# A change to a kernel

A Trainium2 kernel in raw Bass. Each change is traced through the code before it is run; then its result is given, and at the end why.

## The inputs

From the reference program:

~~~python
kernel_name = 'mk_flamingo_gated_d1_seqx_r4_d9e327'
~~~

The reference program's inputs, by name, type and shape:

~~~text
x: float32 [16, 512, 256]
ctx_512: float32 [16, 64, 128]
g_xattn: float32 [1]
g_ffn: float32 [1]
L0_xattn_Wk: float32 [256, 256]
L0_xattn_bk: float32 [256]
L0_xattn_Wq: float32 [256, 256]
L0_xattn_bq: float32 [256]
L0_xattn_Wv: float32 [256, 256]
L0_xattn_bv: float32 [256]
L0_xattn_Wck: float32 [128, 256]
L0_xattn_bck: float32 [256]
L0_xattn_Wcq: float32 [256, 256]
L0_xattn_bcq: float32 [256]
L0_xattn_Wcv: float32 [128, 256]
L0_xattn_bcv: float32 [256]
L0_xattn_Wp: float32 [256, 256]
L0_xattn_bp: float32 [256]
L0_ffn_router_w: float32 [256, 16]
L0_ffn_router_bias: float32 [16]
L0_ffn_expert_gate_w: float32 [15, 256, 128]
L0_ffn_expert_up_w: float32 [15, 256, 128]
L0_ffn_expert_down_w: float32 [15, 128, 256]
L0_ffn_conv_w: float32 [128, 256, 3]
L0_ffn_shared_up_w: float32 [256, 128]
L0_ffn_shared_down_w: float32 [128, 256]
~~~

## The kernel

This version passes the check below. Parts that the changes do not touch are left out, as marked.

~~~python
from contextlib import ExitStack
import concourse.bass as bass
from concourse import mybir
ALU = mybir.AluOpType
ACT = mybir.ActivationFunctionType
F32 = mybir.dt.float32
BF16 = mybir.dt.bfloat16
I32 = mybir.dt.int32
U32 = mybir.dt.uint32
AX = mybir.AxisListType.X
P = 128
HEAD_GROUP = 4
BIG = 1.0e30
EPS = 1e-5
PARTS = {
    "pro": (False, False, True), "first": (False, True, True), "mid": (True, True, True),
    "last": (True, True, False), "post": (True, False, False),
}
class Events:
# ... lines 20 to 23 left out
    def start(self, kind, b):
        n = {k: len(self.names(k)) for k in PARTS}
        if kind == "pro":
            return self.credit
        if kind == "first":
            return self.credit + n["pro"]
        if kind == "mid":
            return self.credit + n["pro"] + n["first"] + (b - 1) * n["mid"]
        end = self.credit + n["pro"] + n["first"] + (self.last_batch - 1) * n["mid"]
        return end if kind == "last" else end + n["last"]
    def upto(self, kind, b, name):
        return self.start(kind, b) + self.names(kind).index(name) + 1
    def slot(self, kind, name, ring):
        before = self.start(kind, 1) - self.credit
        return (before + self.names(kind).index(name)) % ring
ROUTE_UNITS = {(0, 12): ("rT", 0), (0, 13): ("rT", 1), (0, 14): ("rT", 2), (0, 15): ("rT", 3), (0, 17): ("rl",), (1, 9): ("rk",)}
ROUTE_STEPS = {(0, 0): "stats", (0, 2): "aggregate", (0, 10): "normalise", (0, 18): "max", (0, 19): "shift", (0, 22): "sum",
               (1, 0): "invert", (1, 1): "probs", (1, 2): "top", (1, 3): "index", (1, 4): "as float",
# ... lines 42 to 50 stand in the diff
    H, D = 16, C // 16
    E, N = router_w.shape[1], B * T
    KC, QT = C // P, T // P
    HU = H // KC
    ALLC = 3 * T + TC
    Q0, CQ0, K0, KC0 = 0, T, 2 * T, 3 * T
    STACK, MROWS = 6 * D, 3
    SCALE = 1.0 / D ** 0.5
    RING = 3
# ... lines 60 to 62 left out
    PT_SLOT = {n: i for i, n in enumerate(GROUP[2:])}
# ... lines 64 to 71 left out
    def scalar_units(kind):
        prev, cur, nxt = PARTS[kind]
        out = []
        for c in range(KC):
            if nxt and c == 0:
                out += [("xT", t) for t in range(QT)]
            if nxt:
# ... lines 79 to 90 left out
    def vector_units(kind):
        prev, cur, nxt = PARTS[kind]
# ... lines 93 to 105 left out
        if nxt:
# ... lines 107 to 109 left out
        out += slots(1, ("sm", 0), nxt, prev)
        if cur:
            out += [("tU", 1, 0, "x"), ("tU", 1, 0, "s")]
        if nxt:
            out += [("sm", 0, k) for k in range(SM_MID, NSM)]
        return out
    def of_current(names):
        return lambda kind: names if PARTS[kind][1] else []
    def of_next(names):
        return lambda kind: names if PARTS[kind][2] else []
    LB = B - 1
# ... lines 121 to 124 left out
    YADD = Events(lambda kind: ([(1, 1)] if PARTS[kind][0] else []) + ([(0, 0), (0, 1), (1, 0)] if PARTS[kind][1] else []),
                  LB, credit=4)
    SPLIT = Events(of_next([0, 1]), LB)
    MSPLIT = Events(of_current([0, 1]), LB)
    LN = Events(of_next([0]), LB)
    scr = nc.dram_tensor("qk_scratch", (KC, 3, P, ALLC), BF16, kind="Internal").ap()
    mscr = nc.dram_tensor("max_scratch", (KC, 3, HU * 2 * T), BF16, kind="Internal").ap()
    with ExitStack() as st:
        def sb(name, shape, dt=F32):
            return st.enter_context(nc.sbuf_tensor(name, shape, dt))
# ... lines 135 to 164 left out
        q32 = sb("q32", [P, ALLC])
        parts = sb("parts", [P, 3, ALLC], BF16)
# ... lines 167 to 185 left out
        before, ones = sb("before", [P, P], BF16), sb("ones", [P, P], BF16)
# ... lines 187 to 202 left out
        raw = {n: pt[0][:, i, :].rearrange("p (k c) -> p k c", k=KC) for i, n in enumerate(("q", "cq", "k"))}
        raw_ck = pt[0][:, 3, 0:C]
        passed = sem("passed")
        weights_in = sem("weights_in")
# ... lines 207 to 219 left out
        split_done = sem("split_done")
        h_ready = sem("h_ready")
        r_ready = sem("r_ready")
        m_ready = sem("m_ready")
# ... lines 224 to 248 left out
        def over_batches(eng, body):
            body("pro", 0)
            body("first", 0)
# ... lines 252 to 256 left out
        def _(sp):
# ... lines 258 to 264 left out
            def write_parts(kind, b, c):
                sp.wait_ge(split_done, SPLIT.upto(kind, b, c))
                if kind != "pro":
                    sp.wait_ge(stack_in[c], (b + 1) * 7 * 16)
                sp.dma_start(scr[c].rearrange("s p t -> p s t"), parts[:, :, :]).then_inc(scr_written, 16)
            def read_stack(kind, b, c):
                sp.wait_ge(scr_written, 16 * SPLIT.upto(kind, b, c))
# ... lines 272 to 275 left out
                at = 0
                for n in (3, 2, 1):
                    sp.dma_start(stack[c][at:at + n * D, :, 0:K0], rows[0:n * D, :, 0:K0]).then_inc(stack_in[c], 16)
                    at += n * D
                at = 0
                for first, n in ((0, 2), (0, 2), (0, 1), (2, 1)):
                    sp.dma_start(stack[c][at:at + n * D, :, K0:ALLC],
                                 rows[first * D:(first + n) * D, :, K0:ALLC]).then_inc(stack_in[c], 16)
                    at += n * D
# ... lines 285 to 292 left out
            wnat = {"q": W["Wq"], "cq": W["Wcq"], "k": W["Wk"]}
            for n, w in wnat.items():
                sp.dma_start(raw[n], w.rearrange("(k p) c -> p k c", p=P)).then_inc(weights_in, 16)
            sp.dma_start(raw_ck, W["Wck"]).then_inc(weights_in, 16)
            sp.dma_start(wv[:, :, :], W["Wv"].rearrange("(k p) c -> p k c", p=P)).then_inc(weights_in, 16)
            sp.dma_start(wcv[:, :], W["Wcv"]).then_inc(weights_in, 16)
            for i, n in enumerate(("bq", "bcq", "bk", "bck")):
                sp.dma_start(bias_rows[2 * i:2 * i + 2, :], W[n].rearrange("(c p) -> c p", p=P)).then_inc(weights_in, 16)
            for c in range(KC):
                for t in range(QT):
                    sp.dma_start(bv[:, c, t, :], W["bv"][c * P:(c + 1) * P].partition_broadcast(P)).then_inc(weights_in, 16)
            sp.dma_start(bcv[:, :], W["bcv"].partition_broadcast(P)).then_inc(weights_in, 16)
            sp.dma_start(bpg[:, :], W["bp"].partition_broadcast(P)).then_inc(weights_in, 16)
            sp.dma_start(gate[:, :], g_xattn.partition_broadcast(P)).then_inc(weights_in, 16)
            sp.dma_start(wp[:, :, :], W["Wp"].rearrange("(k p) c -> p k c", p=P)).then_inc(weights_in, 16)
# ... lines 308 to 314 left out
            def body(kind, b, two_ahead=True):
                prev, cur, nxt = PARTS[kind]
                if cur:
                    max_rows(kind, b, 0)
                if nxt and two_ahead:
                    sp.wait_ge(xn_ready, LN.upto(kind, b, 0))
                    load_x(1 if kind == "pro" else b + 2)
                elif nxt:
                    sp.wait_ge(xn_ready, LN.upto(kind, b, 0))
                    load_x(B - 1)
                if nxt and two_ahead:
                    sp.wait_ge(scalar_filled, SU.upto(kind, b, ("xT", QT - 1)))
# ... lines 327 to 330 left out
                if nxt:
# ... lines 332 to 344 left out
                if nxt:
# ... lines 346 to 348 left out
            body("first", 0)
            with sp.Fori(1, B - 2) as b:
                body("mid", b)
            body("mid", B - 2, two_ahead=False)
# ... lines 353 to 355 left out
        def _(pool):
# ... lines 357 to 394 left out
            def scatter(b, i):
# ... lines 396 to 398 left out
                pool.indirect_dma_start(
                    out=lists[:, :], out_offset=bass.IndirectOffsetOnAxis(ap=slot[:, i:i + 1], axis=0),
                    in_=tokens[:, i % QT:i % QT + 1], in_offset=None).then_inc(scattered, 16)
            def rstd_of(n):
                pool.wait_ge(mv_ready, n)
                pool.sem_inc(passed, 1)
                pool.tensor_scalar(rstd[:, :], mv[:, :, 1], EPS, None, ALU.add).then_inc(rstd_step, 1)
                pool.wait_ge(rstd_step, n)
                pool.tensor_tensor(rstd[:, :], rstd[:, :], half[:, :], ALU.pow).then_inc(rstd_ready, 1)
            def split_max(kind, b, c):
# ... lines 409 to 414 left out
                h, m, l = (mparts[:, :, i, :] for i in range(3))
                pool.tensor_copy(h, src).then_inc(msplit_step, 1)
                pool.wait_ge(msplit_step, 3 * n - 2)
                pool.tensor_tensor(mres[:, :, :], src, h, ALU.subtract).then_inc(msplit_step, 1)
                pool.wait_ge(msplit_step, 3 * n - 1)
                pool.sem_inc(passed, 1)
                pool.tensor_copy(m, mres[:, :, :]).then_inc(msplit_step, 1)
                pool.wait_ge(msplit_step, 3 * n)
# ... lines 423 to 428 stand in the diff
                    if name[0] == "X":
                        continue
                    s = PT_SLOT[name]
                    pool.wait_ge(scalar_drained, SU.upto(kind, b, ("st", c, len(GROUP) * g + k)))
                    pool.sem_inc(passed, 1)
                    if name[0] == "A":
                        v, pat = pt[g][:, s, 0:P], [[1, P]]
                    else:
# ... lines 437 to 446 left out
            def body(kind, b):
                prev, cur, nxt = PARTS[kind]
                for c in range(KC):
                    if cur:
                        split_max(kind, b, c)
                    if kind == "pro" and c == 0:
                        rstd_of(1)
                    if prev and c == 0:
                        add_cross(kind, b, 1, 1)
                        pool.wait_ge(xr_in, b * 16)
                        for t in range(QT):
                            last = pool.tensor_tensor(xr[:, t, :], xr[:, t, :], bpg[:, :], ALU.add)
                        last.then_inc(xres_ready, 1)
                    if cur and c == 1:
                        add_cross(kind, b, 0, 1)
                    if prev and c == 0:
# ... lines 463 to 469 stand in the diff
                        add_cross(kind, b, c, 0)
                    elif prev:
                        for g in range(2):
                            for i in SCATTERS.get((c, g), ()):
                                scatter(b, i)
            pool.wait_ge(setup_vec, 7)
            pool.wait_ge(y_added, 4)
            pool.wait_ge(route_vec, 6)
# ... lines 478 to 483 left out
        def _(act):
            act.wait_ge(weights_in, 16 * NW)
# ... lines 486 to 491 left out
            def transposed(kind, b):
                for t in range(QT):
                    act.wait_ge(scalar_filled, SU.upto(kind, b, ("xT", t)))
                    ps = bank(kind, ("xT", t))
# ... lines 496 to 499 left out
            def projected(kind, b, c):
                n = SPLIT.upto(kind, b, c)
                if n > 1 if kind == "pro" else True:
                    act.wait_ge(split_done, n - 1)
                for i, (at, w) in enumerate(((Q0, T), (CQ0, T), (K0, T), (KC0, TC))):
                    act.wait_ge(scalar_filled, SU.upto(kind, b, ("proj", c, i)))
                    act.activation(q32[:, at:at + w], bank(kind, ("proj", c, i))[:, 0:w], ACT.Identity,
                                   bias=bias[:, 2 * i + c:2 * i + c + 1]).then_inc(scalar_drained, 1)
            def split_part(kind, b, c, part, quarter):
                n = SPLIT.upto(kind, b, c)
                if quarter == 0 and part == 0:
# ... lines 511 to 513 left out
                if part == 1:
                    act.wait_ge(r_ready, 4 * n - 3 + quarter)
                cols = slice(quarter * ALLC // 4, (quarter + 1) * ALLC // 4)
                act.activation(parts[:, part, cols], q32[:, cols], ACT.Copy).then_inc(m_ready if part else h_ready, 1)
            def unnormalised(kind, b, w, c, g):
# ... lines 519 to 522 left out
                elif PARTS[kind][0]:
# ... lines 524 to 536 left out
            def body(kind, b):
                prev, cur, nxt = PARTS[kind]
                for c in range(KC):
                    if nxt and c == 0:
                        transposed(kind, b)
                    if nxt:
                        projected(kind, b, c)
                    if cur:
                        for k in range(NST):
                            exponentials(kind, b, c, k)
                            for part, first in enumerate((SPLIT_H, SPLIT_M)):
                                if nxt and k in range(first, first + 8, 2):
                                    split_part(kind, b, c, part, (k - first) // 2)
# ... lines 550 to 556 left out
                    elif nxt:
                        for part in range(2):
                            for quarter in range(4):
                                split_part(kind, b, c, part, quarter)
# ... lines 561 to 564 left out
        def _(dve):
            dve.memset(zeros[:, :], 0).then_inc(route_vec, 1)
            dve.wait_ge(weights_in, 16 * NW)
            for i, n in enumerate(("q", "cq", "k")):
# ... lines 569 to 575 left out
            dve.tensor_scalar(wp[:, :, :], wp[:, :, :], gate[:, 0:1], None, ALU.mult).then_inc(setup_vec, 1)
            dve.tensor_scalar(bpg[:, :], bpg[:, :], gate[:, 0:1], None, ALU.mult).then_inc(y_added, 4)
# ... lines 578 to 609 left out
            def ln_apply(n):
                dve.wait_ge(rstd_ready, n)
                for t in range(QT):
                    last = dve.tensor_scalar(xn[:, t, :], xt[:, t, :], mv[:, t, 0:1], rstd[:, t:t + 1],
                                             ALU.subtract, ALU.mult)
# ... lines 615 to 631 left out
            def link(ins):
                chained[0] += 1
                ins.then_inc(route_step, 1)
            def linked(b):
                dve.wait_ge(route_step, (b - 1) * CHAIN + chained[0])
            def route_step_of(kind, b, what):
# ... lines 638 to 650 left out
                elif what == "normalise":
                    dve.wait_ge(rstd2_ready, b)
                    for t in range(QT):
                        last = dve.tensor_scalar(xn2[:, t, :], xr[:, t, :], mv2[:, t, 0:1], rstd2[:, t:t + 1],
                                                 ALU.subtract, ALU.mult)
# ... lines 656 to 668 left out
                elif what == "shift":
                    linked(b)
                    dve.tensor_tensor(logit[:, :, :], logit[:, :, :], m4[:, :].unsqueeze(2).to_broadcast(bc),
                                      ALU.subtract).then_inc(logits_shifted, 1)
# ... lines 673 to 678 left out
                elif what == "probs":
                    linked(b)
                    link(dve.tensor_tensor(prob[:, :, :], prob[:, :, :], z4[:, :].unsqueeze(2).to_broadcast(bc), ALU.mult))
# ... lines 682 to 693 left out
                elif what == "as float":
# ... lines 695 to 704 left out
                elif what == "both":
                    linked(b)
                    dve.tensor_tensor(both[:, :, :], hot[0][:, :, :], hot[1][:, :, :], ALU.add).then_inc(hot_ready, 1)
                    dve.tensor_scalar(wid2[:, :, :], topf[:, :, :], float(E - 1), gate2[:, 0:1], ALU.is_equal, ALU.mult)
                    link(dve.reciprocal(s4[:, :], s4[:, :]))
                elif what == "weigh":
                    linked(b)
                    link(dve.tensor_tensor(w2[:, :, :], top[:, :, 0:2], s4[:, :].unsqueeze(2).to_broadcast([P, QT, 2]),
                                           ALU.mult))
# ... lines 714 to 720 left out
                elif what == "identity":
                    linked(b)
                    link(dve.tensor_tensor(wid2[:, :, :], w2[:, :, :], wid2[:, :, :], ALU.mult))
                elif what == "weights":
                    linked(b)
                    link(dve.tensor_reduce(keep["identity"][:, bass.ds((b - 1) * QT, QT)], wid2[:, :, :], axis=AX,
                                           op=ALU.add))
                    link(dve.scalar_tensor_tensor(out=keep["weight"][:, bass.ds((b - 1) * QT, QT), :], in0=w2[:, :, :],
                                                  scalar=gate2[:, 0:1], in1=wid2[:, :, :], op0=ALU.mult,
                                                  op1=ALU.subtract))
                elif what == "at":
                    dve.wait_ge(vector_drained, VU.upto(kind, b, ("rk",)))
                    for k in range(2):
                        link(dve.tensor_tensor(hot[k][:, :, :], hot[k][:, :, :], place[:, :, :], ALU.mult))
                elif what == "slots":
                    linked(b)
                    for k in range(2):
                        last = dve.tensor_reduce(slotf[:, k, :], hot[k][:, :, :], axis=AX, op=ALU.add)
                    link(last)
                    dve.wait_ge(scattered, 16 * (2 * QT * b - 2))
                    link(dve.tensor_copy(tokens[:, :], tok[:, :]))
                    assert chained[0] == CHAIN, chained
                else:
                    linked(b)
# ... lines 745 to 761 stand in the diff
                        ln_stats(LN.upto(kind, b, 0) + 1)
                    if PARTS[kind][2] and (c, k) == LN_ROWS:
                        dve.wait_ge(scalar_filled, SU.upto(kind, b, ("xT", QT - 1)))
# ... lines 765 to 773 stand in the diff
                                route_step_of(kind, b, table[c, k])
            def maxima(kind, b, c, ks):
                for k in ks:
                    what, qt, h, n = MAXU[k]
                    ps = filled(kind, b, ("sm", c, k))
                    if what == "cross":
                        src, dst = ps[:, :].rearrange("p (h t) -> p h t", t=TC), nmax[c][:, qt, :, 1]
                    else:
# ... lines 782 to 788 left out
            def normalise(kind, b, c, g):
                n = 2 * YADD.upto(kind, b, (c, g)) - 2 * YADD.credit
                h = HU * c + HEAD_GROUP * g
                for w, dst in (("x", yc[g][:, :, :, :]), ("s", y[:, :, h:h + HEAD_GROUP, :])):
# ... lines 793 to 797 left out
                    dve.tensor_tensor(dst, ps[:, :, :, 0:D], recip[w][:, :, :].unsqueeze(3).to_broadcast([P, QT, HEAD_GROUP, D]),
                                      ALU.mult).then_inc(vector_drained, 1)
# ... lines 800 to 807 left out
            def body(kind, b):
                prev, cur, nxt = PARTS[kind]
# ... lines 810 to 821 left out
                for c in range(KC):
                    other = 1 - c
                    if c == 1:
                        if nxt:
# ... lines 826 to 829 left out
                    work = cur if c == 0 else nxt
# ... lines 831 to 840 left out
        def _(pe):
# ... lines 842 to 874 left out
            def transpose_inputs(kind, b):
                pe.wait_ge(xn_ready, LN.upto(kind, b, 0))
                pe.wait_ge(ctx_in, 32 * LN.upto(kind, b, 0))
                for t in range(QT):
                    ps = claim_s(kind, b, ("xT", t))
# ... lines 880 to 884 left out
            def transpose_sums(kind, b, c, g):
                for w in ("x", "s"):
                    ps = claim_v(kind, b, ("tU", c, g, w))
                    pe.wait_ge(pv_drained, PV.upto(kind, b, (w, c, g)) if PARTS[kind][1] and not (c, g) == (1, 1)
# ... lines 889 to 963 left out
            def route_unit(kind, b, name):
# ... lines 965 to 976 left out
                else:
                    pe.wait_ge(hot_ready, b)
                    for t in range(QT + 1):
                        srcs = [(before, t)] if t < QT else []
                        srcs += [(ones, u) for u in range(t)]
                        for i, (m, u) in enumerate(srcs):
# ... lines 983 to 985 left out
            def main(kind, b, c):
                prev, cur, nxt = PARTS[kind]
                work = cur if c == 0 else nxt
                other = 1 - c
                if work:
                    pe.wait_ge(stack_in[other], 16 * 7 * (b + 1 if c == 0 else LN.upto(kind, b, 0)))
# ... lines 992 to 1032 left out
            def body(kind, b):
                prev, cur, nxt = PARTS[kind]
                if cur:
                    value_products(kind, b, 1)
                if nxt:
# ... lines 1038 to 1042 left out
                if nxt:
                    pe.wait_ge(scalar_drained, SU.upto(kind, b, ("xT", QT - 1)))
# ... lines 1045 to 1047 left out
                if nxt:
                    projections(kind, b, 0, (1, 2, 3))
                if prev:
                    output_projection(kind, b)
                main(kind, b, 0)
                if nxt:
                    value_products(kind, b, 0)
                if cur:
                    transpose_sums(kind, b, 0, 1)
                    transpose_max(kind, b, 1)
                if nxt:
# ... lines 1059 to 1065 stand in the diff
    ER, C, I = W["expert_gate_w"].shape
    E = ER + 1
    KC = C // P
    NT = expert_tiles(N, ER)
    xn_rows, lists, results = sc["xn_rows"], sc["lists"], sc["results"]
    with ExitStack() as st:
        def sb(name, shape, dt=F32):
            return st.enter_context(nc.sbuf_tensor(name, shape, dt))
        def ps(name):
            return st.enter_context(nc.psum_tensor(name, [P, 512], F32))
        def sem(name):
            return st.enter_context(nc.semaphore(name))
        passed = sem("passed_expert")
        wgu = sb("wgu", [P, ER, KC, 2, I])
        wd = sb("wd", [P, ER, C])
        ident = sb("ident3", [P, P])
        tiles = sb("tiles", [P, E])
        tiles_i = sb("tiles_i", [P, E], I32)
        ends = [sb(f"ends{i}", [P, E]) for i in range(2)]
        num_i, num = sb("num_i", [1, NT], I32), sb("num", [1, NT])
        ge = sb("ge", [1, NT, ER])
        jump = sb("jump", [P, E])
        spare_row = sb("spare_row", [P, 1])
        row = keep["row"][:, :, :].rearrange("p b t -> p (b t)")
        ROWS = row.shape[1]
        past = sb("past", [P, ROWS, ER])
        back = sb("back", [P, ROWS])
        jumps = sb("jumps", [1, NT, ER])
        expert, offset = sb("expert", [1, NT]), sb("offset", [1, NT])
        NSTEP = NT + 4
        table = sb("table", [1, NSTEP, 4], I32)
        rows_i = sb("rows_i", [1, NT], I32)
        idx = [sb(f"idx{r}", [P, 1], I32) for r in range(LANES)]
        xg = [sb(f"xg{r}", [P, C]) for r in range(LANES)]
        xT = [sb(f"xTe{r}", [P, KC, P]) for r in range(2)]
        sg = [sb(f"sg{r}", [P, I]) for r in range(2)]
        hh = [sb(f"hh{r}", [P, I]) for r in range(2)]
        hT = [sb(f"hT{r}", [P, P]) for r in range(2)]
        yo = [sb(f"yo{r}", [P, C]) for r in range(LANES)]
        psX = [ps(f"psX{r}") for r in range(2)]
        psGU = [ps(f"psGU{r}") for r in range(2)]
        psH = [ps(f"psH{r}") for r in range(2)]
        psY = [ps(f"psY{r}") for r in range(2)]
        weights_in, pool_setup, table_step, table_ready = sem("c_weights"), sem("c_pool"), sem("table_step"), sem("table_ready")
# ... lines 1110 to 1112 left out
        xT_filled, xT_drained = sem("cxT_filled"), sem("cxT_drained")
        gu_filled, silu_ready, h_ready = sem("cgu_filled"), sem("silu_ready"), sem("ch_ready")
        hT_filled, hT_drained = sem("hT_filled"), sem("hT_drained")
        y_filled, y_drained = sem("cy_filled"), sem("cy_drained")
        y_saved = [sem(f"cy_saved{r}") for r in range(LANES)]
        block = st.enter_context(nc.Block())
        @block.sync
        def _(sp):
            for k in range(KC):
                for m, n in enumerate(("expert_gate_w", "expert_up_w")):
                    sp.dma_start(wgu[:, :, k, m, :], W[n][:, k * P:(k + 1) * P, :].rearrange("e p i -> p e i")).then_inc(weights_in, 16)
            sp.dma_start(wd[:, :, :], W["expert_down_w"].rearrange("e i c -> i e c")).then_inc(weights_in, 16)
            sp.wait_ge(rows_ready, 1)
            sp.wait_ge(table_ready, 1)
            LAG = 2 * LANES
            def fetch(i, r, k):
                if not isinstance(k, int) or k > 0:
                    sp.wait_ge(x_in[r], 16 * k)
                row = sp.value_load(rows_i[0:1, bass.ds(i, 1)], min_val=0, max_val=ER * N)
                sp.dma_start(idx[r][:, :], lists[bass.ds(row, P), :]).then_inc(idx_in[r], 16)
            def save(i, r):
                sp.wait_ge(y_drained, i + 1)
                sp.dma_start(results.rearrange("(n p) c -> n p c", p=P)[i], yo[r][:, :]).then_inc(y_saved[r], 16)
# ... lines 1136 to 1138 left out
            with sp.Fori(2, NT // LANES) as k:
# ... lines 1140 to 1142 left out
            for i in range(NT - LAG, NT):
                save(i, i % LANES)
            for r in range(LANES):
                sp.wait_ge(y_saved[r], 16 * NT // LANES)
        @block.gpsimd
        def _(pool):
            pool.memset(ident[:, :], 0.0).then_inc(pool_setup, 1)
            pool.memset(table[:, :, :], 0).then_inc(pool_setup, 1)
            pool.iota(num_i[:, :], pattern=[[1, NT]], base=0, channel_multiplier=0).then_inc(pool_setup, 1)
# ... lines 1152 to 1156 left out
            def gather(r, k):
                if not isinstance(k, int) or k > 0:
                    pool.wait_ge(xT_filled, (k - 1) * LANES + r + 1)
                pool.wait_ge(idx_in[r], 16 * (k + 1))
                pool.sem_inc(passed, 1)
                pool.indirect_dma_start(out=xg[r][:, :], out_offset=None, in_=xn_rows[:, :],
                                        in_offset=bass.IndirectOffsetOnAxis(ap=idx[r][:, 0:1], axis=0)).then_inc(x_in[r], 16)
            for r in range(LANES):
                gather(r, 0)
            with pool.Fori(1, NT // LANES) as k:
                for r in range(LANES):
                    gather(r, k)
        def over_tiles(eng, step):
            for j in range(LANES):
                step(j, j, [j >= s for s in range(4)])
            with eng.Fori(1, NT // LANES) as k:
                for r in range(LANES):
                    step(k * LANES + r, r, [True] * 4)
            for j in range(NT, NT + 3):
                step(j, j % LANES, [j - s < NT for s in range(4)])
        @block.scalar
        def _(act):
            def step(j, r, on):
                if on[0]:
                    act.wait_ge(xT_filled, j + 1)
                    if not isinstance(j, int) or j >= 2:
                        act.wait_ge(gu_filled, j - 1)
                    act.activation(xT[r % 2][:, :, :].rearrange("p k t -> p (k t)"), psX[r % 2][:, 0:C],
                                   ACT.Copy).then_inc(xT_drained, 1)
                if on[1]:
                    q = (r - 1) % 2
                    act.wait_ge(gu_filled, j)
                    if not isinstance(j, int) or j >= 3:
                        act.wait_ge(h_ready, j - 2)
                    act.activation(sg[q][:, :], psGU[q][:, 0:I], ACT.Silu).then_inc(silu_ready, 1)
                if on[3]:
                    q = (r - 3) % 2
                    act.wait_ge(y_filled, j - 2)
                    lane = (r - 3) % LANES
                    if not isinstance(j, int) or j - 3 >= LANES:
                        act.wait_ge(y_saved[lane], rounds(j, r) * 16)
                    act.activation(yo[lane][:, :], psY[q][:, 0:C], ACT.Copy).then_inc(y_drained, 1)
            def rounds(j, r):
                if isinstance(j, int):
                    return (j - 3) // LANES
                return round_of[0] if r == 3 else round_of[0] - 1
            round_of = [None]
            for j in range(LANES):
                step(j, j, [j >= s for s in range(4)])
            for r in range(LANES):
                step(LANES + r, r, [True] * 4)
            with act.Fori(2, NT // LANES) as k:
                round_of[0] = k
                for r in range(LANES):
                    step(k * LANES + r, r, [True] * 4)
            for j in range(NT, NT + 3):
                step(j, j % LANES, [j - s < NT for s in range(4)])
        @block.vector
        def _(dve):
            n = [0]
            def link(ins):
                n[0] += 1
                ins.then_inc(table_step, 1)
                dve.wait_ge(table_step, n[0])
# ... lines 1221 to 1223 left out
            link(dve.tensor_tensor(tiles[:, :], counts, starts, ALU.subtract))
            link(dve.tensor_scalar(tiles[:, :], tiles[:, :], float(P - 1), None, ALU.add))
# ... lines 1226 to 1234 left out
            link(dve.scalar_tensor_tensor(out=jump[:, :], in0=tiles[:, :], scalar=-float(P), in1=jump[:, :],
                                          op0=ALU.mult, op1=ALU.add))
            bc = [1, NT, ER]
            link(dve.tensor_tensor(ge[:, :, :], num[:, :].unsqueeze(2).to_broadcast(bc),
                                   ends[src][0:1, 0:ER].unsqueeze(1).to_broadcast(bc), ALU.is_ge))
            link(dve.tensor_tensor(jumps[:, :, :], ge[:, :, :], jump[0:1, 0:ER].unsqueeze(1).to_broadcast(bc), ALU.mult))
            link(dve.tensor_reduce(expert[:, :], ge[:, :, :], axis=AX, op=ALU.add))
            link(dve.tensor_reduce(offset[:, :], jumps[:, :, :], axis=AX, op=ALU.add))
            link(dve.scalar_tensor_tensor(out=offset[:, :], in0=num[:, :], scalar=float(P), in1=offset[:, :],
                                          op0=ALU.mult, op1=ALU.add))
            link(dve.tensor_scalar(offset[:, :], offset[:, :], float(ER * N), None, ALU.min))
            link(dve.tensor_scalar(expert[:, :], expert[:, :], float(ER - 1), None, ALU.min))
            dve.tensor_copy(rows_i[:, :], offset[:, :]).then_inc(rows_ready, 1)
            link(dve.tensor_scalar(table[:, 1:NT + 1, 0], expert[:, :], float(KC * 2 * I), None, ALU.mult))
            dve.tensor_scalar(table[:, 3:NT + 3, 1], expert[:, :], float(C), None, ALU.mult).then_inc(table_ready, 1)
            bc = [P, ROWS, ER]
            link(dve.tensor_tensor(past[:, :, :], row.unsqueeze(2).to_broadcast(bc),
                                   starts[:, 1:E].unsqueeze(1).to_broadcast(bc), ALU.is_ge))
            link(dve.tensor_tensor(past[:, :, :], past[:, :, :], jump[:, 0:ER].unsqueeze(1).to_broadcast(bc), ALU.mult))
            link(dve.tensor_reduce(back[:, :], past[:, :, :], axis=AX, op=ALU.add))
            link(dve.tensor_scalar(spare_row[:, :], ends[src][:, ER - 1:ER], float(P), None, ALU.mult))
            link(dve.tensor_tensor(back[:, :], row, back[:, :], ALU.subtract))
            link(dve.tensor_scalar(row, back[:, :], spare_row[:, 0:1], None, ALU.min))
            def step(j, r, on):
                if on[1]:
                    q = (r - 1) % 2
# ... lines 1261 to 1263 left out
                    dve.tensor_tensor(hh[q][:, :], sg[q][:, :], psGU[q][:, I:2 * I], ALU.mult).then_inc(h_ready, 1)
                if on[2]:
                    q = (r - 2) % 2
                    dve.wait_ge(hT_filled, j - 1)
                    if not isinstance(j, int) or j >= 4:
                        dve.wait_ge(y_filled, j - 3)
                    dve.tensor_copy(hT[q][:, :], psH[q][:, 0:P]).then_inc(hT_drained, 1)
            over_tiles(dve, step)
        @block.tensor
        def _(pe):
            pe.wait_ge(weights_in, 16 * 5)
            pe.wait_ge(pool_setup, 5)
# ... lines 1276 to 1285 stand in the diff
                    k = j if isinstance(j, int) else None
                    pe.wait_ge(x_in[r], 16 * (j // LANES + 1) if k is not None else 16 * (round_of[0] + 1))
                    for c in range(KC):
                        last = pe.transpose(psX[r % 2][:, c * P:(c + 1) * P], xg[r][:, c * P:(c + 1) * P], ident[:, :])
                    last.then_inc(xT_filled, 1)
                if on[1]:
                    q = (r - 1) % 2
                    pe.wait_ge(xT_drained, j)
# ... lines 1294 to 1302 stand in the diff
                    if not isinstance(j, int) or j >= 4:
                        pe.wait_ge(hT_drained, j - 3)
                    pe.transpose(psH[q][:, 0:P], hh[q][:, :], ident[:, :]).then_inc(hT_filled, 1)
                if on[3]:
                    q = (r - 3) % 2
                    pe.wait_ge(hT_drained, j - 2)
                    if not isinstance(j, int) or j >= 5:
# ... lines 1310 to 1315 stand in the diff
            for r in range(LANES):
                step(LANES + r, r, [True] * 4)
            with pe.Fori(2, NT // LANES) as k:
                round_of[0] = k
                for r in range(LANES):
                    step(k * LANES + r, r, [True] * 4)
            for j in range(NT, NT + 3):
                step(j, j % LANES, [j - s < NT for s in range(4)])
def combine_phase(nc, x1s, g_ffn, W, sc, keep, out):
    B, T, C = out.shape
    QT, KC = T // P, C // P
    I = W["shared_up_w"].shape[1]
    TAPS = W["conv_w"].shape[2]
    PAD = TAPS - 1
    xn_rows, results = sc["xn_rows"], sc["results"]
    with ExitStack() as st:
        def sb(name, shape, dt=F32):
            return st.enter_context(nc.sbuf_tensor(name, shape, dt))
# ... lines 1334 to 1341 left out
        at = [sb(f"at{i}", [P, QT, C]) for i in range(2)]
        xn = [sb(f"d_xn{i}", [P, QT, C]) for i in range(2)]
        xT = sb("d_xT", [P, KC, PAD + T])
        th, h = sb("th", [P, T]), sb("hsh", [P, T])
        conv_raw = sb("conv_raw", [P, C, TAPS])
        conv = sb("conv", [P, KC, TAPS, I])
        up = sb("shared_up", [P, KC, I])
# ... lines 1349 to 1358 left out
        xT_filled, xT_drained = sem("d_xT_filled"), sem("d_xT_drained")
        gu_filled, tanh_ready, silu_ready, h_ready = sem("d_gu"), sem("tanh_ready"), sem("silu_gate"), sem("d_h_ready")
        down_filled, term_added, done = sem("down_filled"), sem("term_added"), sem("d_done")
# ... lines 1362 to 1366 left out
        def over_batches(eng, body):
            body("pro", 0, 0)
            body("first", 0, 0)
            with eng.Fori(0, (B - 2) // 2) as i:
                body("mid", 2 * i + 1, 1)
                body("mid", 2 * i + 2, 0)
            body("last", B - 1, 1)
        def flags(kind):
            return kind != "pro", kind != "last"
        def after(kind, b):
            return 0 if kind == "pro" else b + 1
        def loads(b, par):
# ... lines 1379 to 1399 stand in the diff
            for i in range(2):
                body(B - 2 + i, i, False)
            for i in range(2):
                sp.wait_ge(saved[i], 16 * B // 2)
        @block.gpsimd
        def _(pool):
            pool.memset(ident[:, :], 0.0).then_inc(pool_setup, 1)
            pool.memset(xT[:, :, 0:PAD], 0.0).then_inc(pool_setup, 1)
# ... lines 1408 to 1410 left out
            with pool.Fori(0, B // 2) as k:
                for i in range(2):
                    pool.wait_ge(rows_ready, 2 * k + i + 1)
                    pool.sem_inc(passed, 1)
                    for m in range(2):
                        for t in range(QT):
                            c = m * QT + t
                            pool.indirect_dma_start(
                                out=got[i][:, m, t, :], out_offset=None, in_=results[:, :],
                                in_offset=bass.IndirectOffsetOnAxis(ap=rows[i][:, c:c + 1], axis=0)).then_inc(got_in[i], 16)
        @block.scalar
        def _(act):
            act.wait_ge(loaded, 16 * NL)
            act.activation(gate[:, :], gate[:, :], ACT.Tanh).then_inc(gate_ready, 1)
            def body(kind, b, par):
                cur, nxt = flags(kind)
                n = after(kind, b)
                if cur:
                    act.wait_ge(gu_filled, b + 1)
                    if kind != "first":
                        act.wait_ge(h_ready, b)
                    act.activation(th[:, :], psG[:, :], ACT.Tanh, scale=0.5).then_inc(tanh_ready, 1)
                if nxt:
                    for k in range(KC):
                        act.wait_ge(xT_filled, 2 * n + k + 1)
                        act.activation(xT[:, k, PAD:], psT[k][:, :], ACT.Copy).then_inc(xT_drained, 1)
            over_batches(act, body)
        @block.vector
        def _(dve):
            dve.wait_ge(gate_ready, 1)
            dve.tensor_scalar(down[:, :], down[:, :], gate[:, 0:1], 0.5, ALU.mult, ALU.mult).then_inc(vec_setup, 1)
            dve.wait_ge(pe_setup, 1)
            for k in range(KC):
                dve.tensor_copy(conv[:, k, :, :].rearrange("p a i -> p (a i)"), psT[k][:, 0:TAPS * I]).then_inc(vec_setup, 1)
            def rows_of(b, i):
                dve.tensor_copy(w[i][:, 0, :], keep["identity"][:, bass.ds(b * QT, QT)])
                dve.tensor_copy(w[i][:, 1:3, :], keep["weight"][:, bass.ds(b * QT, QT), :].rearrange("p t k -> p k t"))
                dve.tensor_copy(rows[i][:, :].rearrange("p (m t) -> p m t", m=2),
                                keep["row"][:, bass.ds(b * 2, 2), :]).then_inc(rows_ready, 1)
            def term(i, m, src):
                for t in range(QT):
                    last = dve.scalar_tensor_tensor(out=at[i][:, t, :], in0=src[:, t, :], scalar=w[i][:, m, t:t + 1],
                                                    in1=at[i][:, t, :], op0=ALU.mult, op1=ALU.add)
                last.then_inc(term_added, 1)
            def body(b, par, two_ahead):
                dve.wait_ge(rows_ready, b + 1)
                dve.wait_ge(x1_in[par], loads(b, par))
                dve.wait_ge(xn_in[par], loads(b, par))
                term(par, 0, xn[par])
                dve.wait_ge(tanh_ready, b + 1)
                dve.scalar_tensor_tensor(out=h[:, :], in0=th[:, :], scalar=1.0, in1=psG[:, :],
                                         op0=ALU.add, op1=ALU.mult).then_inc(silu_ready, 1)
                dve.wait_ge(silu_ready, b + 1)
                dve.tensor_tensor(h[:, :], h[:, :], psU[:, :], ALU.mult).then_inc(h_ready, 1)
                dve.wait_ge(got_in[par], 2 * QT * loads(b, par))
                for m in range(2):
                    dve.wait_ge(term_added, 3 * b + m + 1)
                    term(par, m + 1, got[par][:, m, :, :])
                dve.wait_ge(term_added, 3 * b + 3)
                if two_ahead:
                    rows_of(b + 2, par)
                for i in range(2):
                    dve.wait_ge(down_filled, 2 * b + i + 1)
                    d = at[par][:, 2 * i:2 * i + 2, :].rearrange("p t c -> p (t c)")
# ... lines 1475 to 1483 left out
        def _(pe):
            pe.wait_ge(loaded, 16 * NL)
            pe.wait_ge(pool_setup, 3)
            for k in range(KC):
                for a in range(TAPS):
                    last = pe.transpose(psT[k][:, a * I:(a + 1) * I], conv_raw[:, k * P:(k + 1) * P, a], ident[:, :])
            last.then_inc(pe_setup, 1)
            pe.wait_ge(vec_setup, 1 + KC)
            def body(kind, b, par):
                cur, nxt = flags(kind)
                n = after(kind, b)
                if cur:
                    pe.wait_ge(xT_drained, 2 * n)
                    if kind != "first":
                        pe.wait_ge(h_ready, b)
                    for a in range(TAPS):
                        for k in range(KC):
                            pe.matmul(psG[:, :], conv[:, k, a, :], xT[:, k, a:a + T], start=(a == 0 and k == 0),
                                      stop=(a == TAPS - 1 and k == KC - 1))
                    for k in range(KC):
                        last = pe.matmul(psU[:, :], up[:, k, :], xT[:, k, PAD:], start=(k == 0), stop=(k == KC - 1))
                    last.then_inc(gu_filled, 1)
                if nxt:
                    q = 1 - par if cur else 0
                    pe.wait_ge(xn_in[q], loads(n, q))
                    for k in range(KC):
                        for t in range(QT):
                            last = pe.transpose(psT[k][:, t * P:(t + 1) * P], xn[q][:, t, k * P:(k + 1) * P], ident[:, :])
                        last.then_inc(xT_filled, 1)
                if cur:
                    pe.wait_ge(h_ready, b + 1)
                    if kind != "first":
# ... lines 1516 to 1522 left out
def flamingo_gated_block(nc, x, ctx_512, g_xattn, g_ffn, Wk, bk, Wq, bq, Wv, bv, Wck, bck, Wcq, bcq, Wcv, bcv, Wp, bp,
                         router_w, router_bias, expert_gate_w, expert_up_w, expert_down_w, conv_w, shared_up_w,
                         shared_down_w, out):
    B, T, C = x.shape
    N, QT, E = B * T, T // P, router_w.shape[1]
    attention = dict(Wk=Wk, bk=bk, Wq=Wq, bq=bq, Wv=Wv, bv=bv, Wck=Wck, bck=bck, Wcq=Wcq, bcq=bcq, Wcv=Wcv, bcv=bcv,
                     Wp=Wp, bp=bp)
    ffn = dict(router_w=router_w, router_bias=router_bias, expert_gate_w=expert_gate_w, expert_up_w=expert_up_w,
               expert_down_w=expert_down_w, conv_w=conv_w, shared_up_w=shared_up_w, shared_down_w=shared_down_w)
    def dram(name, shape, dt=F32):
        return nc.dram_tensor(name, shape, dt, kind="Internal").ap()
# ... lines 1534 to 1553 left out
def kernel(**inputs):
# ... lines 1555 to 1564 left out
    for i, (shape, dtype) in enumerate(_OUTS):
# ... lines 1566 to 1570 left out
~~~

## The check

Each version is built for the chip and then run in the instruction-level simulator with its race detector on. The run must end, and the outputs must be finite and agree with the reference within bounds. A version can fail by a data race, a semaphore race, a deadlock, NaN or inf, wrong values, a read of memory that it has not written, or a refusal by the build. The simulator fills memory that was never written with NaN and refuses most reads of bytes that still belong to an earlier tile. The race detector takes semaphore waits and drains, with what follows from them, as order. Queue order serves between TensorE's matmuls and transposes, except in the row-tile case below; on another engine it does not order a compute instruction's write after an earlier compute instruction's read, whatever the distance. It also counts as data races, when nothing orders them, two engines on one PSUM bank and 32-partition quadrant, reads included; two matmuls from different row tiles of one tiling mode into one bank and quadrant; and two Pool instructions in which different Q7 cores both read or both write the same 16 partitions, the cores being counted from each operand's start partition. A wait on an engine's compute instruction covers its earlier compute instructions. Most reads of SBUF or PSUM bytes last written under another tensor's name are refused, padding included.

## Change 1, to the kernel above

~~~diff
--- before.py
+++ after.py
@@ -42,9 +42,8 @@
                (1, 5): "hot", (1, 6): "both", (1, 7): "weigh", (1, 8): "identity", (1, 10): "weights", (1, 11): "at",
                (1, 12): "slots", (1, 13): "keep"}
 ROUTE_EXP = 20
-LN_SUMS, LN_ROWS = (1, 9), (1, 17)
-SPLIT_H, SPLIT_M = 1, 5
-SUBTRACT_H, SUBTRACT_M = 3, 7
+LN_SUMS, LN_ROWS = (1, 15), (1, 22)
+SPLIT_H, SPLIT_M, SUBTRACT_H = 1, 5, 3
 def attention_phase(nc, x, ctx, g_xattn, W, x1s, g_ffn, router_w, router_bias, xn_rows, lists, keep):
     B, T, C = x.shape
     TC, CC = ctx.shape[1:]
@@ -423,6 +422,8 @@
                 pool.tensor_tensor(l, mres[:, :, :], m, ALU.subtract).then_inc(msplit_done, 1)
             def mask_group(kind, b, c, g):
                 for k, name in enumerate(GROUP):
+                    if k == 7 and (c, g) == (1, 1) and PARTS[kind][2]:
+                        rstd_of(LN.upto(kind, b, 0) + 1)
                     if k in (3, 4, 5) and PARTS[kind][0]:
                         for i in SCATTERS.get((c, g), ())[k - 3:k - 2]:
                             scatter(b, i)
@@ -463,7 +464,10 @@
                         route_rstd(b)
                     if cur:
                         mask_group(kind, b, c, 0)
-                    if nxt and c == 1:
+                    if nxt:
+                        pool.wait_ge(m_ready, 4 * SPLIT.upto(kind, b, c))
+                        pool.tensor_tensor(parts[:, 2, :], q32[:, :], parts[:, 1, :], ALU.subtract).then_inc(split_done, 1)
+                    if nxt and not cur and c == 1:
                         rstd_of(LN.upto(kind, b, 0) + 1)
                     if cur:
                         mask_group(kind, b, c, 1)
@@ -745,17 +749,11 @@
                     dve.tensor_scalar(tok[:, :], tok[:, :], float(T), None, ALU.add)
                     dve.tensor_copy(keep["row"][:, bass.ds((b - 1) * 2, 2), :], slotf[:, :, :])
                     dve.tensor_copy(slot[:, :], slotf[:, :, :].rearrange("p k t -> p (k t)")).then_inc(slot_ready, 1)
-            def subtract_part(kind, b, c, part, quarter):
+            def subtract_part(kind, b, c, quarter):
                 n = SPLIT.upto(kind, b, c)
                 cols = slice(quarter * ALLC // 4, (quarter + 1) * ALLC // 4)
-                if part == 0:
-                    dve.wait_ge(h_ready, 4 * n - 3 + quarter)
-                    dve.tensor_tensor(q32[:, cols], q32[:, cols], parts[:, 0, cols], ALU.subtract).then_inc(r_ready, 1)
-                else:
-                    dve.wait_ge(m_ready, 4 * n - 3 + quarter)
-                    ins = dve.tensor_tensor(parts[:, 2, cols], q32[:, cols], parts[:, 1, cols], ALU.subtract)
-                    if quarter == 3:
-                        ins.then_inc(split_done, 1)
+                dve.wait_ge(h_ready, 4 * n - 3 + quarter)
+                dve.tensor_tensor(q32[:, cols], q32[:, cols], parts[:, 0, cols], ALU.subtract).then_inc(r_ready, 1)
             def maxima_and_route(kind, b, c, other, work):
                 for k in range(SM_MID):
                     if PARTS[kind][2] and (c, k) == LN_SUMS:
@@ -765,9 +763,8 @@
                         ln_apply(LN.upto(kind, b, 0) + 1)
                     if work:
                         maxima(kind, b, other, (k,))
-                    for part, first in enumerate((SUBTRACT_H, SUBTRACT_M)):
-                        if PARTS[kind][2] and k in range(first, first + 8, 2):
-                            subtract_part(kind, b, c, part, (k - first) // 2)
+                    if PARTS[kind][2] and k in range(SUBTRACT_H, SUBTRACT_H + 8, 2):
+                        subtract_part(kind, b, c, (k - SUBTRACT_H) // 2)
                     if PARTS[kind][0]:
                         for table in (ROUTE_UNITS, ROUTE_STEPS):
                             if (c, k) in table:
@@ -1059,7 +1056,7 @@
                     projections(kind, b, 1, (0, 1, 2, 3))
                 main(kind, b, 1)
             over_batches(pe, body)
-LANES = 4
+LANES = 8
 def expert_tiles(N, ER):
     return (2 * N // P + ER + LANES) // LANES * LANES
 def expert_phase(nc, W, sc, keep, N):
@@ -1276,10 +1273,12 @@
             pe.wait_ge(table_ready, 1)
             wgu_flat = wgu[:, :, :, :, :].rearrange("p e k m i -> p (e k m i)")
             wd_flat = wd[:, :, :].rearrange("p e c -> p (e c)")
+            at = [None]
+            def load_at(j):
+                at[0] = pe.value_load(table[0:1, bass.ds(j, 1), 0], min_val=0, max_val=(ER - 1) * KC * 2 * I)
             def step(j, r, on):
-                if on[1] or on[3]:
-                    at = pe.value_load(table[0:1, bass.ds(j, 1), 0], min_val=0, max_val=(ER - 1) * KC * 2 * I)
-                    down_at = pe.value_load(table[0:1, bass.ds(j, 1), 1], min_val=0, max_val=(ER - 1) * C)
+                if r == 0 or at[0] is None:
+                    load_at(j)
                 if on[0]:
                     if not isinstance(j, int) or j >= 2:
                         pe.wait_ge(xT_drained, j - 1)
@@ -1294,9 +1293,11 @@
                     if not isinstance(j, int) or j >= 3:
                         pe.wait_ge(h_ready, j - 2)
                     for c in range(KC):
-                        last = pe.matmul(psGU[q][:, 0:2 * I], xT[q][:, c, :], wgu_flat[:, bass.ds(at + c * 2 * I, 2 * I)],
+                        last = pe.matmul(psGU[q][:, 0:2 * I], xT[q][:, c, :], wgu_flat[:, bass.ds(at[0] + c * 2 * I, 2 * I)],
                                          start=(c == 0), stop=(c == KC - 1))
                     last.then_inc(gu_filled, 1)
+                if on[3]:
+                    down_at = pe.value_load(table[0:1, bass.ds(j, 1), 1], min_val=0, max_val=(ER - 1) * C)
                 if on[2]:
                     q = (r - 2) % 2
                     pe.wait_ge(h_ready, j - 1)
@@ -1310,6 +1311,9 @@
                         pe.wait_ge(y_drained, j - 4)
                     pe.matmul(psY[q][:, 0:C], hT[q][:, :], wd_flat[:, bass.ds(down_at, C)], start=True,
                               stop=True).then_inc(y_filled, 1)
+                at[0] = None
+                if r < LANES - 1:
+                    load_at(j + 1)
             round_of = [None]
             for j in range(LANES):
                 step(j, j, [j >= s for s in range(4)])
@@ -1379,21 +1383,28 @@
             return 8 * (b - par) + 16
         @block.sync
         def _(sp):
-            def load(b, par):
+            def load_xn(b, par):
                 sp.dma_start(xn[par][:, :, :], xn_rows.rearrange("(b t p) c -> b p t c", p=P, t=QT)[b]).then_inc(xn_in[par], 16)
+            def load_x1(b, par):
                 sp.dma_start(at[par][:, :, :], x1s[b].rearrange("(t p) c -> p t c", p=P)).then_inc(x1_in[par], 16)
             def body(b, par, two_ahead):
+                if two_ahead:
+                    sp.wait_ge(xT_filled, 2 * b + 2)
+                    sp.wait_ge(term_added, 3 * b + 1)
+                    load_xn(b + 2, par)
                 sp.wait_ge(done, 2 * b + 2)
                 sp.dma_start(out[b].rearrange("(t p) c -> p t c", p=P), at[par][:, :, :]).then_inc(saved[par], 16)
                 if two_ahead:
                     sp.wait_ge(saved[par], loads(b, par))
-                    load(b + 2, par)
+                    load_x1(b + 2, par)
             sp.dma_start(conv_raw[:, :, :], W["conv_w"]).then_inc(loaded, 16)
-            load(0, 0)
+            load_xn(0, 0)
+            load_x1(0, 0)
             sp.dma_start(up[:, :, :], W["shared_up_w"].rearrange("(k p) i -> p k i", p=P)).then_inc(loaded, 16)
             sp.dma_start(down[:, :], W["shared_down_w"]).then_inc(loaded, 16)
             sp.dma_start(gate[:, :], g_ffn.partition_broadcast(P)).then_inc(loaded, 16)
-            load(1, 1)
+            load_xn(1, 1)
+            load_x1(1, 1)
             with sp.Fori(0, B // 2 - 1) as i:
                 body(2 * i, 0, True)
                 body(2 * i + 1, 1, True)
~~~

### Trace

1. The hunks, in order.
 - Constants: LN_SUMS (1,9)→(1,15), LN_ROWS (1,17)→(1,22), `SUBTRACT_M` gone.
 - `mask_group`: `rstd_of` at k == 7 of group (1,1) when nxt (`mv`, `rstd`, `mv_ready`, `rstd_step`, `rstd_ready`).
 - Pool body: waits `m_ready`, computes `parts[:, 2, :]`, increments `split_done`; old `rstd_of` kept only for "pro".
 - DVE `subtract_part`: only part 0 remains (`q32`, `h_ready`, `r_ready`).
 - DVE loop: one subtract series at k = 3, 5, 7, 9.
 - `LANES` 4→8: `idx`, `xg`, `yo`, `x_in`, `idx_in`, `y_saved`, NT, LAG.
 - PE expert step: `load_at` one step ahead, `down_at` loaded later (`table`).
 - Combine SP: `load` split into `load_xn` and `load_x1`, with new waits on `xT_filled` and `term_added`.

2. Third split part on Pool. Who writes its inputs? ScalarE writes `parts[:, 1, cols]` with `m_ready`, after `act.wait_ge(r_ready, 4 * n - 3 + quarter)`, and `r_ready` comes from the DVE write of `q32`. Pool waits `4 * SPLIT.upto(kind, b, c)`, so all four quarters and, through `r_ready`, all four DVE writes are covered. fp32 minus bf16 into bf16 in SBUF is the form of `pool.tensor_tensor(l, mres[:, :, :], m, ALU.subtract)`; nothing touches PSUM, which the Trainium skill forbids to GpSimd.
 Who overwrites afterwards? `projected` waits `split_done` n − 1 before writing `q32`, so Pool's reads of `q32` and `parts[:, 1]` are finished. SP's `write_parts` waits the same `split_done`. The guard of `parts` against the previous DMA is in left-out lines 511-513, on ScalarE's first part; Pool's write follows that engine's later `m_ready`.

3. Can the `m_ready` wait lock? Pool reaches it after `mask_group(c, 0)`. ScalarE issues the M quarters after exponentials k = 5, 7, 9, 11, and DVE the subtractions at 3 to 9. The old DVE code needed the same `m_ready` by k = 13. In "pro", ScalarE runs h then m without masks; DVE's c = 0 subtractions need no maxima because `work` is cur. Then `split_done` lets `scr` and `stack_in[0]` proceed, on which main(1) waits. No cycle shows in printed lines; PE's interleaving is left out.

4. Is `rstd_of` late enough and early enough? DVE does stats at (1,15), after the last route step (1,13), so a scatter at k = 3..5 of the Pool group precedes the new wait without needing it. DVE waits `rstd_ready` at (1,22); (0,22) "sum" shows that the loop reaches 22. (1,1) appears in the prev list of `YADD`, so its `add_cross` comes in the next body. For "pro" the retained call follows m_ready of c = 1, which needs DVE k = 9 only. Closed as far as printed.

5. PE table loads. At r = 0 `load_at(j)` runs; each step ends with `load_at(j + 1)` for r < 7 and None at r = 7, so no value crosses a loop edge. In the tail, j = NT + 2 loads index NT + 3; `NSTEP = NT + 4`, and the Pool memset wrote that entry. `down_at` is loaded under `on[3]`, where alone it is used. Closed.

6. Combine. For b = 0: `load_xn(2, 0)` waits `xT_filled` ≥ 2, both transposes of batch 0, and `term_added` ≥ 1, the `term(par, 0, xn[par])` read. For b = 1: 4 and 4. These are the two printed readers of `xn[par]`. `load_x1` stays behind `saved`. Neither wait needs the new load. Closed.

7. LANES = 8: space and sizes. STACK = 6·D must fit 128 partitions with D = C/16 and C a multiple of 128, so C ≤ 256 and `xg`, `yo` grow by at most 8 × 1 KiB. Twelve more semaphores. NT, `LAG = 2 * LANES`, `16 * NT // LANES` and `(j - 3) // LANES` all scale. `q = r % 2` keeps parity, as 8 is even.

8. Does every lane formula scale? ScalarE, before writing `yo[lane]`: `act.wait_ge(y_saved[lane], rounds(j, r) * 16)` with `return round_of[0] if r == 3 else round_of[0] - 1`. No hunk touches this. Tile j − 3 with j = 8k + r has round k for every r ≥ 3 and k − 1 for r < 3. With four lanes r == 3 was the only case of r ≥ 3. With eight, r = 4, 5, 6, 7 also have round k but get k − 1.
 First loop trip, k = 2:
 - r = 3, j = 19: tile 16, lane 0, earlier tiles 0 and 8, waits 32. Right.
 - r = 4, j = 20: tile 17, lane 1, earlier tiles 1 and 9, needs 32, waits 16.
 - r = 5, 6, 7: tiles 18, 19, 20 likewise wait 16.
 - A middle trip k: r = 4 waits 16(k − 1), needs 16k.
 The unrolled part is right: j = 12, r = 4 takes `(12 - 3) // 8` = 1 and waits 16 for tile 1.

9. Does another chain order save(9) before the write for tile 17? `save` reads `yo[1]` by DMA and reports completion only on `y_saved[1]`. ScalarE's wait for 16 is met by tile 1's save. Its wait at j = 19 concerns `y_saved[0]` ≥ 32, tile 8; the Trainium skill says that DMAs are not ordered by queue, so save(8) completed says nothing of save(9). The other gates, `y_filled` ≥ 18 and what feeds it, go through `x_in` and `idx_in`, not through a finished save. SP's loop body is left out, but the tail `range(NT - LAG, NT)` puts saves two rounds behind fetches, which makes save(9) late if anything. So ScalarE's write of `yo[1]` for tile 17 and the DMA read for tile 9 have no order.

10. Does the loop run? `act.Fori(2, NT // LANES)` needs NT ≥ 24. `at[par][:, 2 * i:2 * i + 2, :]` for i in 0, 1 gives QT ≥ 4, T ≥ 512; the batch structure (first, mid loop, a mid, last) gives B ≥ 4. N ≥ 2048, 2N/P ≥ 32, so NT ≥ 40. At least three trips run.

11. Weighing. The attention, table and combine edits close as printed. The unchanged `r == 3` leaves four lanes of eight under-waited on every loop trip. A second effect, save(17) raising `y_saved[1]` while save(9) is in flight, comes later. Wrong rows in `results` are possible, but the unordered write and DMA read are there on every schedule. The forecast is a data race on `yo`, in the expert phase.

Verdict before the run: it fails with a data race (chance of passing: 4 in 100).

### Result

The version failed with a data race.

~~~text
RaceCondition: Single-core race (core 0)
WRITE(yo1) without proper synchronization with prior op READ(yo1) that updates cy_saved1 to 32, but this WRITE only waited on cy_saved1 >= 16. The prior op is SDMA packets on HWDGE queue of SP (qSPDynamicHW) engines 0,1,2,3,4,5,6,7,8,9,10,11,12,13,14,15 (#485 on engine 0).
Prior Instruction I-5564 :  SP DMACopy out=[dt.float32@results_set:R[SP_tmp_5562][[256, 128], [1, 256]], R64[SP_bcreg1_lo:SP_bcreg1_hi]] in=[dt.float32@yo1_set:[[256, 128], [1, 256]], R64[SP_bcreg1_lo:SP_bcreg1_hi]] queue=qSPDynamicHW mode=Copy oob_is_err=True cce_op=AluOpType.bypass single_packet=False ant_dge_precooked=True  update:S[cy_saved1]+=16
Current Instruction I-6110 : ACT Activation wait:S[cy_saved1]>=R[Activation_tmp_6061] out=[dt.float32@yo1_set:[[256, 128], [1, 256]]] in=[dt.float32@psY1_set:[[512, 128], [1, 256]], 0, 1, 0] func=ActivationFunctionType.Copy  update:S[cy_drained]++1
~~~

## Trying a fix

Step 8 found it. The message's I-6110 is the ScalarE write of `yo1`, waiting `cy_saved1` >= 16; I-5564 is the SP save whose update makes 32. The `r == 3` test gives r = 4 the count k - 1; with `LANES = 8` it must hold for every r >= 3.

~~~diff
--- before.py
+++ after.py
@@ -1197,5 +1197,5 @@
                 if isinstance(j, int):
                     return (j - 3) // LANES
-                return round_of[0] if r == 3 else round_of[0] - 1
+                return round_of[0] if r >= 3 else round_of[0] - 1
             round_of = [None]
             for j in range(LANES):
~~~

Tile 8k + r - 3 now waits for k saves of its lane when r >= 3 and k - 1 otherwise, so tile 17 waits for 32. The longer waits could lock only if a save needed the later write; save(9) needs tile 9 drained and likely fetches that need only earlier transposes. No other printed lane formula shows the slip. A second fault in the later combine phase, or in left-out SP lines, remains the risk. Chance of passing: 88 in 100.

The patched version passed the check.

The pass confirms that the one changed line orders ScalarE's writes of `yo` behind the saves, and that the longer waits do not deadlock; the patched version was not run on a chip. It cures the fault without surplus order: for r ≥ 3 a lane has k earlier saves, and all k are counted. It gives up no part of the change. The forecast's remark on fetches before save(9) rests on left-out SP lines, as its "likely" says.

## Why change 1 failed

The deciding rule is the Trainium skill's page on DMA: a transfer has landed only once its full semaphore increment has arrived, and neither a shared queue nor another lane's earlier save stands in for it. With `LANES = 4`, r = 3 was the sole r ≥ 3, so the untouched test counted every earlier save. A chip lacks that order too, so a late save could store the next tile's rows; not run.

The trace in hindsight. The forecast before the run was right. Step 8 decided it by running `rounds` for r = 3 to 7; step 9 found no other chain, and the message confirms its pair, save(9) and tile 17. Steps 2, 3 and 4 lean on left-out lines of the attention phase (the DMA guard of `parts`, PE's interleaving). The patched version keeps those edits, the table loads of step 5 and the combine edits of step 6, and passes with them together, though no run tested one alone. Step 9's remark that saves run two rounds behind fetches is a guess from the tail. The second effect in step 11, save(17) raising `y_saved[1]` while save(9) is in flight, is absent from the patched version, since ScalarE then waits for 16k before the write that save(17) reads.

To carry over. When the number of ring buffers changes, recompute for every residue r each wait formula that tests r against a fixed number, such as `r == 3`, even if the diff leaves that line alone.
